# A change to a kernel

A Trainium2 kernel in raw Bass. Each change is traced through the code before it is run; then its result is given, and at the end why.

## The inputs

From the reference program:

~~~python
kernel_name = 'mk_gnn_resnorm_d2_gnn_r8_e57a64'
~~~

The reference program's inputs, by name, type and shape:

~~~text
x: float32 [12500, 64]
src: int32 [400000]
dst: int32 [400000]
L0_gnn_W1: float32 [128, 64]
L0_gnn_b1: float32 [64]
L0_gnn_W2: float32 [64, 64]
L0_gnn_b2: float32 [64]
L1_gnn_W: float32 [64, 256]
L1_gnn_att_src: float32 [1, 4, 64]
L1_gnn_att_dst: float32 [1, 4, 64]
L1_gnn_bias: float32 [64]
~~~

## The kernel

This version passes the check below. Parts that the changes do not touch are left out, as marked.

~~~python
import concourse.bass as bass
from concourse import mybir
from contextlib import ExitStack
N, E, D, H = 12500, 400000, 64, 4
P = 128
NB = -(-N // P)
LAST = N - (NB - 1) * P
TG = 8
GE = TG * P
GS = 8
TS = TG * GS
NT = E // P
NG = -(-E // GE)
NS = -(-NG // GS)
G = NS * GS
T = G * TG
EP = T * P
XW = D + 1 + H
UW = H * (D + 1)
YW = UW + H + 1
BIG = 2.0 ** 100
STEPS = G + NB - 1
PAST = GS + 3
BF = 3 * D
PADNODE = 1000000
NC = -(-NT // P)
RL = NT - (NC - 1) * P
NU = -(-NC // 4)
NCH = 7
BC = NB // NCH
LN_OPS = 7
EPS = 1e-5
def build(nc, x, src, dst, W1, b1, W2, b2, W, att_src, att_dst, bias, out, q_dram, x_dram, srcT_dram,
          dstT_dram, dst_dram):
    f32, i32, bf16 = mybir.dt.float32, mybir.dt.int32, mybir.dt.bfloat16
    ALU, ACT, AX = mybir.AluOpType, mybir.ActivationFunctionType, mybir.AxisListType
    ds = bass.ds
    ctx = ExitStack()
    with ctx:
        def sb(name, shape, dt=f32):
            return ctx.enter_context(nc.sbuf_tensor(name, shape, dt))
        def sem(name):
            return ctx.enter_context(nc.semaphore(name))
# ... lines 44 to 46 left out
        S = sb("S", [P, 4 * TG, P], bf16)
        ST = sb("ST", [P, TG, P], bf16)
        Y = sb("Y", [P, TG, YW])
# ... lines 50 to 66 left out
        adst = sb("adst", [P, NB, H])
        adp = sb("adp", [P, NB, 3, H], bf16)
        Mx = sb("Mx", [P, NB, H])
        adx = sb("adx", [P, TG, H])
        zz = sb("zz", [P, 2, TG, H])
# ... lines 72 to 74 left out
        nz = sb("nz", [P, 3, H])
# ... lines 76 to 78 left out
        ee = sb("ee", [P, 2, H])
        Tm = sb("Tm", [P, H, D + 1])
# ... lines 81 to 99 left out
        pu = ctx.enter_context(nc.psum_tensor("pu", [P, 2 * 512], f32))
        ps = [ctx.enter_context(nc.psum_tensor(f"ps{i}", [P, 512], f32)) for i in range(6)]
        ps += [pu[:, 0:512], pu[:, 512:1024]]
        x0 = state[:, 0:NB * D].rearrange("p (b d) -> p b d", d=D)
        pq = state[:, NB * D:4 * NB * D].bitcast(bf16).rearrange("p (b k c) -> p b k c", k=3, c=2 * D)
# ... lines 105 to 114 left out
        h1T = rowA[:, 0:4 * P].rearrange("p (t e) -> p t e", e=P)
        Sf = S[:, 2 * TG:4 * TG, :].rearrange("p t n -> p (t n)").bitcast(f32).rearrange("p (t n) -> p t n", n=P)
        rows_i = big[:, 0:NC * P].bitcast(i32)
        rows_f = big[:, NC * P:2 * NC * P]
# ... lines 119 to 130 left out
        LAGS = [{"rel": 0, "S": 0, "stp0": 0, "stp1": 0, "sts0": 0, "sts1": 0, "z0": 0, "z1": 0, "az0": 0,
                 "az1": 0, "h0": 1, "h1": 1, "htp0": 1, "htp1": 1, "hts0": 1, "hts1": 1, "z2": 1, "az2": 1,
                 "h2": 2, "hi": 2, "rest": 2, "mid": 2, "lo": 3, "U": 3, "acc": 4},
                {"rel": 0, "S": 0, "stp0": 0, "stp1": 0, "sts0": 0, "sts1": 0, "ad": 0, "adx": 1, "zz": 1,
                 "lz": 1, "dw": 1, "w": 1, "sf0": 1, "sf1": 2, "y0": 2, "y1": 2, "U0": 2, "U1": 2, "nz": 3,
                 "nl": 3, "np": 3, "mnew": 3, "dd": 3, "e": 3, "mb": 3, "tm": 3, "old": 3, "acc": 4}]
        L = [{n: sem(f"l{l}_{n}") for n in LAGS[l]} for l in range(2)]
        class Turn:
            def __init__(self, eng, l, sn, r=0, b=0, tail=-1):
                self.eng, self.l, self.sn, self.r, self.b, self.tail = eng, l, sn, r, b, tail
                self.values = {}
            def has(self, lag):
                return lag > self.tail
            def after(self, stage, back):
                if back not in self.values:
                    value = self.sn + (PAST + 1 - back)
                    self.values[back] = value if isinstance(value, int) else self.eng.snap(value)
                self.eng.wait_ge(L[self.l][stage], self.values[back])
        class Past:
            def __init__(self, eng, name, n, top):
                self.eng, self.top = eng, top
                self.regs = [eng.alloc_register(f"{name}{j}") for j in range(n)]
                for x in self.regs:
                    eng.reg_mov(x, 0)
            def back(self, n):
                return self.eng.snap(self.regs[n - 1], min_val=0, max_val=self.top)
            def push(self, value):
                for a, b in zip(self.regs[::-1], self.regs[-2::-1]):
                    self.eng.reg_mov(a, b)
                self.eng.reg_mov(self.regs[0], value)
        def tails(eng, l, turn):
            for k in range(4):
                turn(Turn(eng, l, STEPS + k, tail=k))
        def prime(eng, l, names):
            for n in names.split():
                eng.sem_inc(L[l][n], PAST - LAGS[l][n])
# ... lines 167 to 179 left out
        def supers(eng, body):
            with eng.Fori(0, NS // 2) as q:
                body(q * 2, q, 0)
                body(q * 2 + 1, q, 1)
            if NS % 2:
                body(NS - 1, NS // 2, 0)
        def apart(eng):
            eng.sem_inc(idle, 1)
        def steps(eng, l, i, first, turn):
            apart(eng)
            with eng.Fori(0, GS) as r:
                g = i * GS + r
                b0 = eng.snap(first, min_val=0, max_val=NB - 1)
                b1 = eng.value_load(Bt[0:1, ds(g + (GS + 1), 1)], min_val=0, max_val=NB - 1)
                with eng.Fori(b0, b1 + 1) as b:
                    turn(Turn(eng, l, eng.snap(g + b), r, b))
                eng.reg_mov(first, b1)
        def first_block(eng, name):
            first = eng.alloc_register(name)
            eng.reg_mov(first, eng.value_load(Bt[0:1, GS:GS + 1], min_val=0, max_val=NB - 1))
            return first
        @block.sync
        def _(sp):
# ... lines 203 to 212 left out
            sp.dma_start(wsb[:, :], W[:, :]).then_inc(s["load"], 16)
            sp.dma_start(attb[:, 0, :], att_src.rearrange("a h d -> a (h d)").to_broadcast([D, H * D])
                         ).then_inc(s["load"], 16)
            sp.dma_start(attb[:, 1, :], att_dst.rearrange("a h d -> a (h d)").to_broadcast([D, H * D])
                         ).then_inc(s["load"], 16)
            sp.dma_start(dst_dram[0:E].rearrange("(a c) -> a c", a=16),
# ... lines 219 to 234 left out
                def chunk(i, q, half):
                    sp.wait_ge(gdone, i + (l * NS + 1))
                    sp.dma_start(idx[:, half, :], srcT_dram[:, ds(i * TS, TS)]).then_inc(idx_in[half], 16)
                    sp.wait_ge(free_d, i + (l * NS + 1))
                    sp.dma_start(dstc[:, half, :], dstT_dram[:, ds(i * TS, TS)]).then_inc(dst_in[half], 16)
                    if l:
                        sp.wait_ge(sgv, i * 4 + 1)
                        for h in range(H):
                            sp.dma_start(rowD[h * GS:(h + 1) * GS, :],
                                         dst_dram[ds(i * (GS * GE), GS * GE)].rearrange("(g e) -> g e", g=GS)
                                         ).then_inc(row_in, 16)
# ... lines 246 to 278 left out
                def gathers(i, q, half):
                    n = q + 1 + (0 if l == 0 else (NS - NS // 2 if half == 0 else NS // 2))
                    pool.wait_ge(idx_in[half], n * 16)
                    gone = pool.value_load(Bt[0:1, ds(i * GS, 1)], min_val=0, max_val=NB - 1)
                    pool.wait_ge(L[l]["y1" if l else "z1"], i * GS + gone + (PAST - GS))
                    apart(pool)
                    for t in range(TS):
                        o = (g1 if l else g0r)[:, half * TS + t, :]
                        nc.gpsimd.indirect_dma_start(
                            o, None, x_dram if l else q_dram,
                            bass.IndirectOffsetOnAxis(ap=idx[:, half, t:t + 1], axis=0)
                        ).then_inc(gath[l][half], 16)
                supers(pool, gathers)
        @block.vector
        def _(dve):
            v = nc.vector
            count = [0]
            def link(ins):
                count[0] += 1
                ins.then_inc(vch, 1)
                dve.wait_ge(vch, count[0])
# ... lines 300 to 325 left out
            for k in range(2):
                link(v.tensor_tensor(attb[:, k, :], attb[:, k, :], wsb[:, :], ALU.mult))
                link(v.tensor_reduce(va[:, k * H:(k + 1) * H],
                                     attb[:, k, :].rearrange("p (h d) -> p h d", h=H), AX.X, ALU.add))
            link(v.tensor_copy(b2r[:, 1, :].rearrange("p (t d) -> p t d", d=D),
                               b2r[:, 0:1, 0:D].to_broadcast([1, TG, D])))
            link(v.tensor_copy(b2p[:, 0, :], b2r[:, 1, :]))
            link(v.tensor_tensor(b2r[:, 1, :], b2r[:, 1, :], b2p[:, 0, :], ALU.subtract))
# ... lines 334 to 344 left out
                def part(n):
                    return pq[:, ds(k * 2, 2), n, :]
                def split(n, ins):
                    ins.then_inc(spl, 1)
                    dve.wait_ge(spl, k * 3 + n)
# ... lines 350 to 353 left out
            def hv(ap, h):
                return ap[:, h * 4:(h + 1) * 4, :]
            def onehot(k, half, buf):
                k.after("S", 1)
                v.tensor_scalar(rel[:, :], dstc[:, half, ds(k.r * TG, TG)], blk[:, ds(k.b, 1)], None,
                                ALU.subtract).then_inc(L[k.l]["rel"], 1)
                k.after("rel", 0)
                v.tensor_tensor(S[:, ds(buf, TG), :], iota[:, :].unsqueeze(1).to_broadcast([P, TG, P]),
                                rel[:, :].unsqueeze(2).to_broadcast([P, TG, P]),
                                ALU.is_equal).then_inc(L[k.l]["S"], 1)
            blocks = Past(dve, "block", 4, NB - 1)
            def turn0(half):
                m = L[0]
                def turn(k):
                    if k.has(4):
                        b = blocks.back(4 - max(k.tail, 0))
                        k.after("U", 4)
                        k.after("acc", 5)
                        v.tensor_tensor(x0[:, ds(b, 1), :], x0[:, ds(b, 1), :],
                                        ps[6][:, 0:D].unsqueeze(1), ALU.add).then_inc(m["acc"], 1)
                    if k.has(3):
                        k.after("mid", 3)
                        v.tensor_tensor(h2p[:, 2, :], h2, h2p[:, 1, :], ALU.subtract).then_inc(m["lo"], 1)
                    if k.has(0):
                        onehot(k, half, (k.sn % 4) * TG)
                    elif k.has(3):
                        k.after("lo", 3)
                    if k.has(1):
                        for h in range(2):
                            k.after(f"az{h}", 1)
                            v.tensor_tensor(hv(h1, h), ps[4 + h][:, 0:256].rearrange("p (t d) -> p t d", d=D),
                                            hv(az1, h), ALU.max).then_inc(m[f"h{h}"], 1)
                    if k.has(2):
                        k.after("az2", 2)
                        v.tensor_tensor(h2, ps[7][:, :], az2, ALU.max).then_inc(m["h2"], 1)
                        k.after("hi", 2)
                        v.tensor_tensor(h2, h2, h2p[:, 0, :], ALU.subtract).then_inc(m["rest"], 1)
                    if k.has(0):
                        blocks.push(k.b)
                return turn
            first0 = first_block(dve, "first0")
            def steps0(i, q, half):
                dve.wait_ge(dst_in[half], (q + 1) * 16)
                steps(dve, 0, i, first0, turn0(half))
                dve.sem_inc(free_d, 1)
# ... lines 399 to 410 left out
            def norm(first, y, o):
                base = first
                with dve.Fori(0, NCH) as c:
# ... lines 414 to 417 left out
                    def lk(ins):
                        k[0] += 1
                        ins.then_inc(lnv, 1)
                        dve.wait_ge(lnv, c * LN_OPS + (base * NCH * LN_OPS + k[0]))
                    lk(v.tensor_reduce(mm, yy, AX.X, ALU.add))
                    lk(v.tensor_scalar(mm, mm, 1.0 / D, None, ALU.mult))
                    lk(v.tensor_tensor(yy, yy, mm.unsqueeze(2).to_broadcast([P, BC, D]), ALU.subtract))
                    lk(v.tensor_tensor(ln_t, yy, yy, ALU.mult))
                    lk(v.tensor_reduce(vv, ln_t, AX.X, ALU.add))
                    v.tensor_scalar(vv, vv, 1.0 / D, EPS, ALU.mult, ALU.add).then_inc(lna, 1)
                    dve.wait_ge(lna, c * 2 + (base * 2 * NCH + 2))
                    apart(dve)
                    lk(v.reciprocal(vv, vv))
                    lk(v.tensor_tensor(o(c), yy, vv.unsqueeze(2).to_broadcast([P, BC, D]), ALU.mult))
            norm(0, lambda c: x0[:, ds(c * BC, BC), :], lambda c: x1[:, ds(c * BC, BC), 0:D])
            with dve.Fori(0, NB // 2) as k:
# ... lines 434 to 437 left out
                v.tensor_copy(x1[:, ds(k * 2, 2), D + 1:XW], pv[:, :, 0:H]).then_inc(tab1["v"], 1)
                v.tensor_copy(adst[:, ds(k * 2, 2), :], pv[:, :, H:2 * H]).then_inc(tab1["v"], 1)
            dve.wait_ge(tab1["v"], 2 * (NB // 2) + 1)
            link(v.tensor_copy(adp[:, :, 0, :], adst[:, :, :]))
            link(v.tensor_tensor(Mx[:, :, :], adst[:, :, :], adp[:, :, 0, :], ALU.subtract))
            link(v.tensor_copy(adp[:, :, 1, :], Mx[:, :, :]))
            link(v.tensor_tensor(adp[:, :, 2, :], Mx[:, :, :], adp[:, :, 1, :], ALU.subtract))
            link(v.tensor_tensor(Mx[:, :, :], x1[:, :, D + 1:XW], adst[:, :, :], ALU.add))
            link(v.scalar_tensor_tensor(Mx[:, :, :], Mx[:, :, :], 0.2, Mx[:, :, :], ALU.mult, ALU.max))
            for h in range(H):
                link(v.tensor_copy(acc[:, :, h, :], x1[:, :, 0:D + 1]))
            link(v.memset(S[:, :, :], 0.0))
            link(v.memset(rowR[:, 0:1], -BIG))
            link(v.memset(rowR[:, GE:GE + 1], -BIG))
            link(v.memset(ps[2][:, :], 0.0))
            link(v.memset(ps[6][:, :], 0.0))
# ... lines 454 to 457 left out
            link(v.memset(wb[:, :, :], 0.0))
            link(v.memset(Tm[:, :, :], 0.0))
            prime(dve, 1, "rel S adx zz lz dw y0 y1 nz nl np mnew dd old acc")
            dve.sem_inc(clean, 1)
            def maxima(i, q, half):
                def lk(n, ins):
                    ins.then_inc(dvs, 1)
                    dve.wait_ge(dvs, i * 8 + n)
                dve.wait_ge(row_in, i * (16 * H) + 16 * H)
                lk(1, v.tensor_tensor(rowR[:, 1:GE], rowD[:, 1:GE], rowD[:, 0:GE - 1], ALU.not_equal))
                lk(2, v.tensor_scalar(rowR[:, 1:GE], rowR[:, 1:GE], -BIG, None, ALU.mult))
                dve.wait_ge(gath[1][half], q * (16 * TS) + 16 * TS)
                dve.sem_inc(gdone, 1)
# ... lines 471 to 475 left out
                for h in range(2):
                    lk(3 + h, v.tensor_tensor_scan(rowF[:, h * 512:h * 512 + 512],
                                                   rowR[:, h * 512:h * 512 + 512], ps[3 + h][0:32, :],
                                                   -BIG if h == 0 else rowF[:, 511:512], ALU.add, ALU.max))
                rowM = rowD[:, :].bitcast(f32)
                v.tensor_tensor_scan(rowM[:, ::-1], rowR[:, 1:GE + 1][:, ::-1], rowF[:, ::-1],
                                     -BIG, ALU.add, ALU.max).then_inc(sgv, 1)
                dve.wait_ge(sgv, i * 4 + 3)
                v.tensor_scalar(rowF[0:GS, :], rowR[0:GS, 1:GE + 1], -1.0, None, ALU.is_lt).then_inc(sgv, 1)
                dve.wait_ge(sgp, i * 2 + 2)
                own = ds(half * TS, TS)
                pm = ps[5][:, 0:TG * 32].rearrange("p (j h g) -> p j h g", j=TG, h=H)
                for h in range(H):
                    a = v.tensor_copy(edgeM[:, own, h].rearrange("p (g j) -> p j g", j=TG), pm[:, :, h, :])
                lk(5, a)
                fl = ps[5][:, 256:256 + TG * GS].rearrange("p (j g) -> p j g", j=TG)
                lk(6, v.tensor_copy(edgeE[:, own, H].rearrange("p (g j) -> p j g", j=TG), fl))
                lk(7, v.tensor_tensor(edgeE[:, own, 0:H], edgeM[:, own, :],
                                      edgeE[:, own, H:H + 1].to_broadcast([P, TS, H]), ALU.mult))
                lk(8, v.tensor_scalar(edgeE[:, own, H].rearrange("p (g j) -> p j g", j=TG), fl, BIG, None,
                                      ALU.mult))
                dve.sem_inc(sgv, 1)
            tiles = Past(dve, "tile", 2, 2 * TS - TG)
            blocks1 = Past(dve, "blk", 4, NB - 1)
            def weigh(k, h, at):
                k.after(f"U{h}", 3)
                rows = slice(h * 4, h * 4 + 4)
                v.tensor_tensor(Y[:, rows, 0:UW].rearrange("p t (h d) -> p t h d", h=H),
                                g1[:, ds(at + h * 4, 4), 0:D + 1].unsqueeze(2).to_broadcast([P, 4, H, D + 1]),
                                wb[:, rows, :].unsqueeze(3).to_broadcast([P, 4, H, D + 1]),
                                ALU.mult).then_inc(L[1][f"y{h}"], 1)
            def turn1(half):
                m = L[1]
                def turn(k):
                    t = max(k.tail, 0)
                    if k.has(2):
                        at = tiles.back(2 - t)
                        k.after("w", 2)
                        weigh(k, 0, at)
                    if k.has(4):
                        ab = acc[:, ds(blocks1.back(4 - t), 1), :, :].rearrange("p b h d -> p (b h) d")
                        k.after("tm", 4)
                        v.tensor_tensor(ab, ab, Tm[:, :, :], ALU.add).then_inc(m["acc"], 1)
                    if k.has(1):
                        here = tiles.back(1)
                        k.after("ad", 1)
                        v.tensor_reduce(adx[:, :, :],
                                        ps[2][:, 0:TG * 3 * H].rearrange("p (t k h) -> p t h k", k=3, h=H),
                                        AX.X, ALU.add).then_inc(m["adx"], 1)
                        k.after("adx", 1)
                        v.tensor_tensor(zz[:, 0], g1[:, ds(here, TG), D + 1:XW], adx[:, :, :], ALU.add)
                        v.tensor_tensor(zz[:, 1], edgeM[:, ds(here, TG), :], adx[:, :, :], ALU.add
                                        ).then_inc(m["zz"], 1)
                        zf = zz[:, :, :, :].rearrange("p a t h -> p (a t h)")
                        k.after("zz", 1)
                        v.scalar_tensor_tensor(lz[:, :, :, :].rearrange("p a t h -> p (a t h)"), zf, 0.2, zf,
                                               ALU.mult, ALU.max).then_inc(m["lz"], 1)
                        k.after("lz", 1)
                        v.tensor_tensor(dw[:, :, :], lz[:, 0], lz[:, 1], ALU.subtract).then_inc(m["dw"], 1)
                    if k.has(0):
                        k.after("sf1", 2)
                        onehot(k, half, (k.sn % 2) * TG)
                    if k.has(3):
                        b = blocks1.back(3 - t)
                        mb = Mx[:, ds(b, 1), :]
                        bank = ((k.sn + 1) % 2) * 512 + UW
                        k.after("U1", 3)
                        k.after("mb", 4)
                        v.tensor_tensor(nz[:, 0:1, :], pu[:, ds(bank, H)].unsqueeze(1), adst[:, ds(b, 1), :],
                                        ALU.add).then_inc(m["nz"], 1)
                        k.after("nz", 3)
                        v.scalar_tensor_tensor(nz[:, 1, :], nz[:, 0, :], 0.2, nz[:, 0, :], ALU.mult, ALU.max
                                               ).then_inc(m["nl"], 1)
                        k.after("nl", 3)
                        v.scalar_tensor_tensor(nz[:, 2, :], pu[:, ds(bank + H, 1)].to_broadcast([P, H]), -BIG,
                                               nz[:, 1, :], ALU.add, ALU.add).then_inc(m["np"], 1)
                        k.after("np", 3)
                        v.tensor_tensor(mnew[:, :].unsqueeze(1), nz[:, 2:3, :], mb, ALU.max
                                        ).then_inc(m["mnew"], 1)
                        k.after("mnew", 3)
                        v.tensor_tensor(dd[:, 0:1, :], mb, mnew[:, :].unsqueeze(1), ALU.subtract)
                        v.tensor_tensor(dd[:, 1, :], nz[:, 2, :], mnew[:, :], ALU.subtract).then_inc(m["dd"], 1)
                    if k.has(2):
                        weigh(k, 1, at)
                    if k.has(3):
                        ab = acc[:, ds(b, 1), :, :].rearrange("p b h d -> p (b h) d")
                        k.after("e", 3)
                        v.tensor_tensor(ab, ab, ee[:, 0, :].unsqueeze(2).to_broadcast([P, H, D + 1]), ALU.mult
                                        ).then_inc(m["old"], 1)
                    if k.has(0):
                        tiles.push(k.r * TG + half * TS)
                        blocks1.push(k.b)
                return turn
            first1 = first_block(dve, "first1")
            def steps1(i, q, half):
                maxima(i, q, half)
                dve.wait_ge(dst_in[half], (q + 1 + (NS - NS // 2 if half == 0 else NS // 2)) * 16)
                steps(dve, 1, i, first1, turn1(half))
                dve.sem_inc(free_d, 1)
            supers(dve, steps1)
            tails(dve, 1, turn1(0))
            dve.wait_ge(L[1]["acc"], STEPS + PAST)
            link(v.tensor_scalar(Mx[:, :, :], acc[:, :, :, D], 1e-16, None, ALU.add))
            link(v.reciprocal(Mx[:, :, :], Mx[:, :, :]))
            link(v.tensor_scalar(Mx[:, :, :], Mx[:, :, :], 1.0 / H, None, ALU.mult))
            link(v.memset(ones[:, :], 1.0))
            o2 = Y[:, 0:2, 0:H * D].rearrange("p t (h d) -> p t h d", h=H)
            with dve.Fori(0, NB // 2) as k:
                dve.wait_ge(fin["m"], k + 1)
                for t in range(2):
                    a = v.tensor_tensor(o2[:, t], acc[:, ds(k * 2 + t, 1), :, 0:D].rearrange("p b h d -> p (b h) d"),
                                        Mx[:, ds(k * 2 + t, 1), :].rearrange("p b h -> p (b h)").unsqueeze(2)
                                        .to_broadcast([P, H, D]), ALU.mult)
                a.then_inc(fin["st"], 1)
                dve.wait_ge(fin["m"], k + 2)
                v.tensor_tensor(x1[:, ds(k * 2, 2), 0:D], x1[:, ds(k * 2, 2), 0:D],
                                ps[6][:, 0:2 * D].rearrange("p (b d) -> p b d", b=2), ALU.add).then_inc(fin["v"], 1)
            dve.wait_ge(fin["v"], NB // 2 + 1)
            norm(1, lambda c: x1[:, ds(c * BC, BC), 0:D], lambda c: x1[:, ds(c * BC, BC), 0:D])
        @block.tensor
        def _(pe):
            t_ = nc.tensor
            pe.wait_ge(s["idn"], 2)
            for k in range(2):
                pe.wait_ge(s["rf"], k + 1)
                for c in range(NC):
                    n = P if c < NC - 1 else RL
                    u, j = k * NU + c // 4, c % 4
                    if j == 0 and u >= 2:
                        pe.wait_ge(s["rc"], u - 1)
                    last = t_.transpose(ps[u % 2][:, j * P:j * P + n], rows_f[0:n, c * P:c * P + P],
                                        ident[0:n, 0:n])
                    if j == 3 or c == NC - 1:
                        last.then_inc(s["rt"], 1)
            pe.wait_ge(s["load"], 11 * 16)
            with pe.Fori(0, NB // 2) as k:
                pe.wait_ge(tab0["st"], k + 1)
                for j in range(2):
                    last = t_.transpose(ps[4][0:D + 1, j * P:j * P + P], st2[:, j, :], ident[:, :])
                last.then_inc(tab0["tp"], 1)
                pe.wait_ge(tab0["tc"], k + 1)
                pe.wait_ge(tab0["v"], k + 1)
                for j in range(2):
                    last = t_.matmul(ps[5][:, j * 2 * D:(j + 1) * 2 * D], stT[:, j, :], w1[:, :],
                                     start=True, stop=True)
                last.then_inc(tab0["m"], 1)
            pe.wait_ge(s["bt"], 2)
            def transposes(k, buf):
                k.after("S", 0)
                hot = S[:, ds(buf, TG), :]
                for h in range(2):
                    k.after(f"sts{h}", 1)
                    o = ps[h][:, 0:2 * P].bitcast(bf16)
                    for t in range(4):
                        last = t_.transpose(o[:, t * P:t * P + P], hot[:, h * 4 + t, :], identb[:, :])
                    last.then_inc(L[k.l][f"stp{h}"], 1)
            def turn0(half):
                m = L[0]
                def turn(k):
                    if k.has(3):
                        buf = ((k.sn + 1) % 4) * TG
                        hot = S[:, ds(buf, TG), :]
                        k.after("lo", 3)
                        for t in range(TG):
                            for j in range(3):
                                last = t_.matmul(ps[6][:, 0:D],
                                                 hot[:, t, :],
                                                 h2p[:, j, t * D:t * D + D], start=(t + j == 0),
                                                 stop=(t == TG - 1 and j == 2))
                        last.then_inc(m["U"], 1)
                    if k.has(0):
                        transposes(k, (k.sn % 4) * TG)
                    if k.has(1):
                        for h in range(2):
                            k.after(f"h{h}", 1)
                            k.after(f"hts{h}", 2)
                            for j in range(2):
                                last = t_.transpose(ps[2 + h][:, j * P:j * P + P],
                                                    h1[:, h * 4 + 2 * j:h * 4 + 2 * j + 2, :]
                                                    .rearrange("p t d -> p (t d)"), ident[:, :])
                            last.then_inc(m[f"htp{h}"], 1)
                    if k.has(0):
                        for h in range(2):
                            k.after(f"sts{h}", 0)
                            for j in range(3):
                                t_.matmul(ps[4 + h][:, 0:256], identb[:, :],
                                          g0[:, ds(k.r * TG + (half * TS + 4 * h), 4), j, :], start=(j == 0),
                                          stop=False, skip_group_check=True)
                            for t in range(4):
                                for j in range(3):
                                    last = t_.matmul(ps[4 + h][:, t * D:t * D + D], ST[:, h * 4 + t, :],
                                                     pq[:, ds(k.b, 1), j, 0:D], start=False,
                                                     stop=(t == 3 and j == 2), skip_group_check=True)
                            last.then_inc(m[f"z{h}"], 1)
                    if k.has(1):
                        k.after("h2", 2)
                        t_.matmul(ps[7][:, :], onesb[:, :], b2q[:, :], start=True, stop=False,
                                  skip_group_check=True)
                        for j in range(4):
                            if j % 2 == 0:
                                k.after(f"hts{j // 2}", 1)
                            last = t_.matmul(ps[7][:, j * P:j * P + P], h1T[:, j, :], w2d[:, :], start=False,
                                             stop=(j == 3), skip_group_check=True)
                        last.then_inc(m["z2"], 1)
                return turn
            first0 = first_block(pe, "pe_first0")
            def steps0(i, q, half):
                pe.wait_ge(gath[0][half], q * (16 * TS) + 16 * TS)
                pe.sem_inc(gdone, 1)
                steps(pe, 0, i, first0, turn0(half))
            pe.wait_ge(s["b2in"], 16)
            pe.wait_ge(s["idb"], 1)
            prime(pe, 0, "stp0 stp1 htp0 htp1 z0 z1 U z2")
            pe.sem_inc(gdone, 2)
            pe.wait_ge(clean, 1)
            supers(pe, steps0)
            tails(pe, 0, turn0(0))
            with pe.Fori(0, NB // 2) as k:
                pe.wait_ge(tab1["st"], k + 1)
                apart(pe)
                for j in range(2):
                    last = t_.transpose(ps[4][0:D, j * P:j * P + P], st2[:, j, 0:D], ident[:, :])
                last.then_inc(tab1["tp"], 1)
                pe.wait_ge(tab1["tc"], k + 1)
                pe.wait_ge(tab1["v"], k * 2 + 1)
                for j in range(2):
                    last = t_.matmul(ps[5][:, j * 2 * H:(j + 1) * 2 * H], stT[0:D, j, :], va[:, :], start=True, stop=True)
                last.then_inc(tab1["m"], 1)
            def turns(i):
                pe.wait_ge(sgv, i * 4 + 2)
                apart(pe)
                for j in range(TG):
                    last = t_.transpose(ps[3 + j // 4][0:32, (j % 4) * P:(j % 4) * P + P], edgeA[:, j, :], ident[:, :])
                last.then_inc(sgp, 1)
                rowM = rowD[:, :].bitcast(f32)
                pe.wait_ge(sgv, i * 4 + 4)
                apart(pe)
                for j in range(TG):
                    t_.transpose(ps[5][:, j * 32:j * 32 + 32], rowM[:, j * P:(j + 1) * P], ident[0:32, 0:32])
                for j in range(TG):
                    last = t_.transpose(ps[5][:, 256 + j * GS:256 + j * GS + GS],
                                        rowF[0:GS, j * P:(j + 1) * P], ident[0:GS, 0:GS])
                last.then_inc(sgp, 1)
            def sums(k, h):
                k.after(f"sf{h}", 2)
                k.after(f"y{h}", 2)
                for t in range(h * 4, h * 4 + 4):
                    last = t_.matmul(pu[:, ds((k.sn % 2) * 512, YW)], Sf[:, t, :], Y[:, t, :], start=(t == 0),
                                     stop=(t == 7))
                last.then_inc(L[1][f"U{h}"], 1)
            def turn(k):
                if k.has(2):
                    k.after("tm", 4)
                    sums(k, 0)
                if k.has(0):
                    transposes(k, (k.sn % 2) * TG)
                if k.has(0):
                    dests = adp[:, ds(k.b, 1), :, :].rearrange("p b k h -> p (b k h)")
                    k.after("adx", 1)
                    for h in range(2):
                        k.after(f"sts{h}", 0)
                        for t in range(h * 4, h * 4 + 4):
                            last = t_.matmul(ps[2][:, t * 3 * H:(t + 1) * 3 * H], ST[:, t, :], dests,
                                             start=True, stop=True)
                    last.then_inc(L[1]["ad"], 1)
                if k.has(2):
                    sums(k, 1)
            first1 = first_block(pe, "pe_first1")
            def steps1(i, q, half):
                turns(i)
                steps(pe, 1, i, first1, turn)
            prime(pe, 1, "stp0 stp1 ad U0 U1")
            pe.wait_ge(clean, 2)
            supers(pe, steps1)
            tails(pe, 1, turn)
            pe.wait_ge(s["wf"], 16 * (H + 1))
            with pe.Fori(0, NB // 2) as k:
                pe.wait_ge(fin["st"], k + 1)
                for j in range(2):
                    for u in range(2):
                        last = t_.transpose(ps[4][:, (j * 2 + u) * P:(j * 2 + u + 1) * P],
                                            Y[:, j, u * P:u * P + P], ident[:, :])
                last.then_inc(fin["tp"], 1)
                pe.wait_ge(fin["tc"], k + 1)
                pe.wait_ge(fin["v"], k + 1)
                for j in range(2):
                    o = ps[6][:, j * D:j * D + D]
                    t_.matmul(o, Sf[:, j * 2, :], wf[:, 0, :], start=True, stop=False)
                    t_.matmul(o, Sf[:, j * 2 + 1, :], wf[:, 1, :], start=False, stop=False)
                    last = t_.matmul(o, ones[:, :], biasr[:, :], start=False, stop=True)
                last.then_inc(fin["m"], 1)
        @block.scalar
        def _(act):
            a_ = nc.scalar
            with nc.allow_non_contiguous_dma(reason="one destination per group"):
                act.dma_start(Bt[0:1, GS:GS + NG], dst.rearrange("(g e) -> g e", e=64)[0::GE // 64, 0:1]
                              .rearrange("g e -> e g")).then_inc(s["b_ld"], 16)
            for k, a in enumerate((src, dst)):
                if k:
                    act.wait_ge(s["rf"], 1)
                act.dma_start(rows_i[:, 0:(NC - 1) * P].rearrange("p (c e) -> p c e", e=P),
                              a[0:(NC - 1) * P * P].rearrange("(c p e) -> p c e", p=P, e=P)
                              ).then_inc(s["rows_in"], 16)
                act.dma_start(rows_i[0:RL, (NC - 1) * P:NC * P],
                              a[(NC - 1) * P * P:E].rearrange("(p e) -> p e", e=P)).then_inc(s["rows_in"], 16)
            for k, table in enumerate((srcT, dstT)):
                for q in range(NU):
                    act.wait_ge(s["rt"], k * NU + q + 1)
                    n = min(4 * P, NT - q * 4 * P)
                    a_.copy(table[:, q * 4 * P:q * 4 * P + n], ps[(k * NU + q) % 2][:, 0:n]).then_inc(s["rc"], 1)
            def copied(m, rows):
                with act.Fori(0, NB // 2) as k:
                    act.wait_ge(m["tp"], k + 1)
                    a_.copy(stT[0:rows, :, :], ps[4][0:rows, 0:2 * P].rearrange("p (a b) -> p a b", a=2)
                            ).then_inc(m["tc"], 1)
            copied(tab0, D + 1)
            act.wait_ge(s["bt"], 2)
            def to_sbuf(k):
                for h in range(2):
                    k.after(f"stp{h}", 0)
                    a_.copy(ST[:, h * 4:h * 4 + 4, :],
                            ps[h][:, 0:2 * P].bitcast(bf16).rearrange("p (t n) -> p t n", t=4)
                            ).then_inc(L[k.l][f"sts{h}"], 1)
            def turn0(k):
# ... lines 800 to 802 left out
                if k.has(2):
                    k.after("U", 3)
                    k.after("h2", 2)
                    a_.copy(h2p[:, 0, :], h2).then_inc(m["hi"], 1)
                if k.has(1):
                    for h in range(2):
                        k.after(f"htp{h}", 1)
                        a_.copy(h1T[:, h * 2:h * 2 + 2, :], ps[2 + h][:, 0:2 * P].rearrange("p (t n) -> p t n", t=2)
                                ).then_inc(m[f"hts{h}"], 1)
                if k.has(2):
                    k.after("rest", 2)
                    a_.copy(h2p[:, 1, :], h2).then_inc(m["mid"], 1)
                if k.has(0):
                    for h in range(2):
                        k.after(f"z{h}", 0)
                        a_.mul(az1[:, h * 4:h * 4 + 4, :],
                               ps[4 + h][:, 0:256].rearrange("p (t d) -> p t d", d=D), 0.01
                               ).then_inc(m[f"az{h}"], 1)
                if k.has(1):
                    k.after("z2", 1)
                    a_.mul(az2, ps[7][:, :], 0.01).then_inc(m["az2"], 1)
            first0 = first_block(act, "act_first0")
            def steps0(i, q, half):
                steps(act, 0, i, first0, turn0)
            prime(act, 0, "sts0 sts1 hts0 hts1 az0 az1 az2 hi mid")
            act.wait_ge(clean, 1)
            supers(act, steps0)
            tails(act, 0, turn0)
            def roots(base):
                with act.Fori(0, NCH) as c:
                    act.wait_ge(lna, c * 2 + (base * 2 * NCH + 1))
                    vv = var[:, ds(c * BC, BC)]
                    a_.activation(vv, vv, ACT.Sqrt).then_inc(lna, 1)
            roots(0)
            copied(tab1, D)
            act_tiles = Past(act, "act_tile", 2, 2 * TS - TG)
            act_blocks = Past(act, "act_block", 3, NB - 1)
            def ends(k, h, back):
                k.after(f"U{h}", back + 1)
                at = act_tiles.back(back - max(k.tail, 0))
                a_.copy(Y[:, h * 4:h * 4 + 4, UW:YW], edgeE[:, ds(at + h * 4, 4), :])
                a_.copy(Sf[:, h * 4:h * 4 + 4, :], S[:, ds(((k.sn + back) % 2) * TG + 4 * h, 4), :]
                        ).then_inc(L[1][f"sf{h}"], 1)
            def turn1(half):
                m = L[1]
                def turn(k):
                    if k.has(2):
                        ends(k, 1, 2)
                    if k.has(1):
                        ends(k, 0, 1)
                    if k.has(3):
                        k.after("dd", 3)
                        a_.activation(ee[:, :, :], dd[:, :, :], ACT.Exp).then_inc(m["e"], 1)
                        b = act_blocks.back(3 - max(k.tail, 0))
                        a_.copy(Mx[:, ds(b, 1), :], mnew[:, :].unsqueeze(1)).then_inc(m["mb"], 1)
                    if k.has(0):
                        to_sbuf(k)
                    if k.has(1):
                        k.after("y1", 2)
                        a_.activation(wb[:, :, :], dw[:, :, :], ACT.Exp).then_inc(m["w"], 1)
                    if k.has(3):
                        k.after("old", 3)
                        for h in range(H):
                            a = a_.activation(Tm[:, h, :], pu[:, ds(((k.sn + 1) % 2) * 512 + h * (D + 1), D + 1)],
                                              ACT.Copy, scale=ee[:, 1, h:h + 1])
                        a.then_inc(m["tm"], 1)
                    if k.has(0):
                        act_tiles.push(k.r * TG + half * TS)
                        act_blocks.push(k.b)
                return turn
            first1 = first_block(act, "act_first1")
            def steps1(i, q, half):
                a_.activation(warm[:, 1:2], warm[:, 0:1], ACT.Exp)
                steps(act, 1, i, first1, turn1(half))
            prime(act, 1, "sts0 sts1 w sf0 sf1 e mb tm")
            act.wait_ge(clean, 2)
            act.wait_ge(sgv, 5)
            supers(act, steps1)
            tails(act, 1, turn1(0))
            with act.Fori(0, NB // 2) as k:
                act.wait_ge(fin["tp"], k + 1)
                a_.copy(Sf[:, 0:4, :], ps[4][:, :].rearrange("p (t n) -> p t n", t=4)).then_inc(fin["tc"], 1)
            roots(1)
_IN = ["x", "src", "dst", "L0_gnn_W1", "L0_gnn_b1", "L0_gnn_W2", "L0_gnn_b2", "L1_gnn_W", "L1_gnn_att_src",
       "L1_gnn_att_dst", "L1_gnn_bias"]
def kernel(**inputs):
    import numpy as _np
    import concourse.bacc as _bacc
    from concourse import mybir as _mybir
    from concourse.bass_utils import run_bass_kernel_spmd as _run
    nc = _bacc.Bacc("TRN2", target_bir_lowering=False, num_devices=1)
    f32, i32 = _mybir.dt.float32, _mybir.dt.int32
    arrays, args = {}, []
    for name in _IN:
        a = _np.ascontiguousarray(inputs[name])
        arrays["in_" + name] = a
        args.append(nc.dram_tensor("in_" + name, a.shape, _mybir.dt.from_np(a.dtype), kind="ExternalInput").ap())
    args.append(nc.dram_tensor("out_0", (N, D), f32, kind="ExternalOutput").ap())
    for name, shape, dt in (("q_dram", (NB * P, BF), _mybir.dt.bfloat16), ("x_dram", (NB * P, XW), f32),
                            ("srcT_dram", (P, T), i32), ("dstT_dram", (P, T), f32), ("dst_dram", (EP,), i32)):
        args.append(nc.dram_tensor(name, shape, dt, kind="Internal").ap())
# ... lines 904 to 907 left out
~~~

## The check

Each version is built for the chip and then run in the instruction-level simulator with its race detector on. The run must end, and the outputs must be finite and agree with the reference within bounds. A version can fail by a data race, a semaphore race, a deadlock, NaN or inf, wrong values, a read of memory that it has not written, or a refusal by the build. The simulator fills memory that was never written with NaN and refuses most reads of bytes that still belong to an earlier tile. The race detector takes semaphore waits and drains, with what follows from them, as order. Queue order serves between TensorE's matmuls and transposes, except in the row-tile case below; on another engine it does not order a compute instruction's write after an earlier compute instruction's read, whatever the distance. It also counts as data races, when nothing orders them, two engines on one PSUM bank and 32-partition quadrant, reads included; two matmuls from different row tiles of one tiling mode into one bank and quadrant; and two Pool instructions in which different Q7 cores both read or both write the same 16 partitions, the cores being counted from each operand's start partition. A wait on an engine's compute instruction covers its earlier compute instructions. Most reads of SBUF or PSUM bytes last written under another tensor's name are refused, padding included.

## Change 1, to the kernel above

~~~diff
--- before.py
+++ after.py
@@ -514,47 +514,53 @@
                         weigh(k, 0, at)
                     if k.has(4):
                         ab = acc[:, ds(blocks1.back(4 - t), 1), :, :].rearrange("p b h d -> p (b h) d")
+                        k.after("old", 4)
                         k.after("tm", 4)
                         v.tensor_tensor(ab, ab, Tm[:, :, :], ALU.add).then_inc(m["acc"], 1)
                     if k.has(1):
                         here = tiles.back(1)
+                        zf = zz[:, :, :, :].rearrange("p a t h -> p (a t h)")
                         k.after("ad", 1)
                         v.tensor_reduce(adx[:, :, :],
                                         ps[2][:, 0:TG * 3 * H].rearrange("p (t k h) -> p t h k", k=3, h=H),
                                         AX.X, ALU.add).then_inc(m["adx"], 1)
+                    if k.has(3):
+                        b = blocks1.back(3 - t)
+                        mb = Mx[:, ds(b, 1), :]
+                        ends = pu[:, ds(((k.sn + 1) % 2) * 512, YW)]
+                        k.after("U1", 3)
+                        v.tensor_tensor(nz[:, 0:1, :], ends[:, UW:UW + H].unsqueeze(1), adst[:, ds(b, 1), :],
+                                        ALU.add).then_inc(m["nz"], 1)
+                    if k.has(1):
                         k.after("adx", 1)
                         v.tensor_tensor(zz[:, 0], g1[:, ds(here, TG), D + 1:XW], adx[:, :, :], ALU.add)
                         v.tensor_tensor(zz[:, 1], edgeM[:, ds(here, TG), :], adx[:, :, :], ALU.add
                                         ).then_inc(m["zz"], 1)
-                        zf = zz[:, :, :, :].rearrange("p a t h -> p (a t h)")
+                    if k.has(3):
+                        k.after("nz", 3)
+                        v.scalar_tensor_tensor(nz[:, 1, :], nz[:, 0, :], 0.2, nz[:, 0, :], ALU.mult, ALU.max
+                                               ).then_inc(m["nl"], 1)
+                    if k.has(1):
                         k.after("zz", 1)
                         v.scalar_tensor_tensor(lz[:, :, :, :].rearrange("p a t h -> p (a t h)"), zf, 0.2, zf,
                                                ALU.mult, ALU.max).then_inc(m["lz"], 1)
+                    if k.has(3):
+                        k.after("nl", 3)
+                        v.scalar_tensor_tensor(nz[:, 2, :], ends[:, UW + H:YW].to_broadcast([P, H]), -BIG,
+                                               nz[:, 1, :], ALU.add, ALU.add).then_inc(m["np"], 1)
+                    if k.has(1):
                         k.after("lz", 1)
                         v.tensor_tensor(dw[:, :, :], lz[:, 0], lz[:, 1], ALU.subtract).then_inc(m["dw"], 1)
-                    if k.has(0):
-                        k.after("sf1", 2)
-                        onehot(k, half, (k.sn % 2) * TG)
                     if k.has(3):
-                        b = blocks1.back(3 - t)
-                        mb = Mx[:, ds(b, 1), :]
-                        bank = ((k.sn + 1) % 2) * 512 + UW
-                        k.after("U1", 3)
-                        k.after("mb", 4)
-                        v.tensor_tensor(nz[:, 0:1, :], pu[:, ds(bank, H)].unsqueeze(1), adst[:, ds(b, 1), :],
-                                        ALU.add).then_inc(m["nz"], 1)
-                        k.after("nz", 3)
-                        v.scalar_tensor_tensor(nz[:, 1, :], nz[:, 0, :], 0.2, nz[:, 0, :], ALU.mult, ALU.max
-                                               ).then_inc(m["nl"], 1)
-                        k.after("nl", 3)
-                        v.scalar_tensor_tensor(nz[:, 2, :], pu[:, ds(bank + H, 1)].to_broadcast([P, H]), -BIG,
-                                               nz[:, 1, :], ALU.add, ALU.add).then_inc(m["np"], 1)
                         k.after("np", 3)
                         v.tensor_tensor(mnew[:, :].unsqueeze(1), nz[:, 2:3, :], mb, ALU.max
                                         ).then_inc(m["mnew"], 1)
                         k.after("mnew", 3)
                         v.tensor_tensor(dd[:, 0:1, :], mb, mnew[:, :].unsqueeze(1), ALU.subtract)
                         v.tensor_tensor(dd[:, 1, :], nz[:, 2, :], mnew[:, :], ALU.subtract).then_inc(m["dd"], 1)
+                    if k.has(0):
+                        k.after("sf1", 2)
+                        onehot(k, half, (k.sn % 2) * TG)
                     if k.has(2):
                         weigh(k, 1, at)
                     if k.has(3):
@@ -716,19 +722,19 @@
                     last = t_.transpose(ps[5][:, 256 + j * GS:256 + j * GS + GS],
                                         rowF[0:GS, j * P:(j + 1) * P], ident[0:GS, 0:GS])
                 last.then_inc(sgp, 1)
-            def sums(k, h):
-                k.after(f"sf{h}", 2)
-                k.after(f"y{h}", 2)
+            def sums(k, h, back):
+                k.after(f"sf{h}", back)
+                k.after(f"y{h}", back)
+                bank = pu[:, ds(((k.sn + back) % 2) * 512, YW)]
                 for t in range(h * 4, h * 4 + 4):
-                    last = t_.matmul(pu[:, ds((k.sn % 2) * 512, YW)], Sf[:, t, :], Y[:, t, :], start=(t == 0),
+                    last = t_.matmul(bank, Sf[:, t, :], Y[:, t, :], start=(t == 0),
                                      stop=(t == 7))
                 last.then_inc(L[1][f"U{h}"], 1)
             def turn(k):
-                if k.has(2):
-                    k.after("tm", 4)
-                    sums(k, 0)
                 if k.has(0):
                     transposes(k, (k.sn % 2) * TG)
+                if k.has(2):
+                    sums(k, 1, 2)
                 if k.has(0):
                     dests = adp[:, ds(k.b, 1), :, :].rearrange("p b k h -> p (b k h)")
                     k.after("adx", 1)
@@ -738,14 +744,16 @@
                             last = t_.matmul(ps[2][:, t * 3 * H:(t + 1) * 3 * H], ST[:, t, :], dests,
                                              start=True, stop=True)
                     last.then_inc(L[1]["ad"], 1)
-                if k.has(2):
-                    sums(k, 1)
+                if k.has(1):
+                    k.after("tm", 3)
+                    sums(k, 0, 1)
             first1 = first_block(pe, "pe_first1")
             def steps1(i, q, half):
                 turns(i)
                 steps(pe, 1, i, first1, turn)
             prime(pe, 1, "stp0 stp1 ad U0 U1")
             pe.wait_ge(clean, 2)
+            sums(Turn(pe, 1, -1), 0, 1)
             supers(pe, steps1)
             tails(pe, 1, turn)
             pe.wait_ge(s["wf"], 16 * (H + 1))
@@ -848,24 +856,24 @@
                 def turn(k):
                     if k.has(2):
                         ends(k, 1, 2)
-                    if k.has(1):
-                        ends(k, 0, 1)
                     if k.has(3):
                         k.after("dd", 3)
                         a_.activation(ee[:, :, :], dd[:, :, :], ACT.Exp).then_inc(m["e"], 1)
                         b = act_blocks.back(3 - max(k.tail, 0))
                         a_.copy(Mx[:, ds(b, 1), :], mnew[:, :].unsqueeze(1)).then_inc(m["mb"], 1)
+                    if k.has(3):
+                        k.after("e", 3)
+                        for h in range(H):
+                            a = a_.activation(Tm[:, h, :], pu[:, ds(((k.sn + 1) % 2) * 512 + h * (D + 1), D + 1)],
+                                              ACT.Copy, scale=ee[:, 1, h:h + 1])
+                        a.then_inc(m["tm"], 1)
+                    if k.has(1):
+                        ends(k, 0, 1)
                     if k.has(0):
                         to_sbuf(k)
                     if k.has(1):
                         k.after("y1", 2)
                         a_.activation(wb[:, :, :], dw[:, :, :], ACT.Exp).then_inc(m["w"], 1)
-                    if k.has(3):
-                        k.after("old", 3)
-                        for h in range(H):
-                            a = a_.activation(Tm[:, h, :], pu[:, ds(((k.sn + 1) % 2) * 512 + h * (D + 1), D + 1)],
-                                              ACT.Copy, scale=ee[:, 1, h:h + 1])
-                        a.then_inc(m["tm"], 1)
                     if k.has(0):
                         act_tiles.push(k.r * TG + half * TS)
                         act_blocks.push(k.b)
~~~

### Trace

1. The diff, hunk by hunk.
- Vector `turn1`: adds `k.after("old", 4)` before the `Tm` add; moves `zf` up; interleaves the `nz`/`nl`/`np` chain (lag 3) with the `adx`/`zz`/`lz`/`dw` chain (lag 1); drops `k.after("mb", 4)`; names the bank slice `ends`; moves `onehot` after `dd`.
- Tensor `sums`: gains `back`, which sets the waits on `sf{h}`, `y{h}` and the bank of `pu`.
- Tensor `turn`: `sums(k, 1, 2)` now follows the transposes; `sums(k, 0, 1)` runs last, under `has(1)`, after `k.after("tm", 3)`.
- Tensor setup: adds `sums(Turn(pe, 1, -1), 0, 1)` before `supers(pe, steps1)`.
- Scalar `turn1`: the `Tm` block moves up behind `e`, waits on `e` instead of `old`; `ends(k, 0, 1)` moves below it.

2. Counting rule. `after(stage, back)` waits for `sn + PAST + 1 - back`, with `PAST = GS + 3 = 11`. `prime` sets a semaphore to `PAST - LAGS`. A stage of lag n handles item sn - n at turn sn, and leaves 11 + (sn - n) + 1. So the wait means that item sn - back has passed the stage. The diff leaves `LAGS` alone: `sf0` 1, `y0` 2, `U0` 2, `tm` 3, `e` 3, `old` 3.

3. Vector chain: does the earlier `nz` read of `pu` meet a Tensor write in the same bank? At turn sn it reads bank (sn+1)%2 for item sn-3, after `U1` of item sn-3. The next write to that bank is item sn-1's `sums(…, 0, 1)`, at Tensor turn sn, behind `tm` of item sn-3. `tm` waits in order behind `e`, which waits for `dd`, which lies after `np` in the Vector chain. The bank reads on both engines thus precede that write. This closes by `k.after("tm", 3)`. Scalar's `Tm` read and Vector's `np` read of that bank are ordered too: Scalar waits `dd` first.

4. Dropped `mb` wait: does `mnew` overwrite bytes Scalar still reads, or does the `Mx` read precede Scalar's write of the same block? Scalar's turn issues the `Mx` copy, then the `Tm` activations with `then_inc(tm)`. Vector now does `k.after("tm", 4)` for item sn-4 before the `nz` chain, at the same turn. By the check's rule a wait on a compute instruction covers the engine's earlier compute instructions, so the `mb` copy is covered. At turn 0 this needs `tm` 8, and it is primed to 11 - 3 = 8. That closes.

5. Moved `Tm`: does dropping Scalar's `old` wait let `Tm` be overwritten while Vector still adds it? Scalar's next `Tm` write, at turn sn, waits `e` item sn-3, which follows `dd` of that turn, and Vector's `dd` lies after the add of item sn-4 in its turn. A wait on `dd` covers that add. The added `old` wait orders the scaled `acc` write before the add. That closes as well.

6. `U0` counting with the new place. Prime gives 9. The prelude adds one, giving 10, for item -2. Turn sn of `sums(k, 0, 1)` then gives 11 + sn, the count for item sn-1. Over STEPS + 1 turns it ends at STEPS + 11, as `PAST` requires. The count itself is right.

7. The prelude's own waits. `Turn(pe, 1, -1)` has sn = -1, so `after("sf0", 1)` waits for -1 + 11 + 1 - 1 = 10. Scalar's `prime` sets `sf0` to 11 - 1 = 10: met. `after("y0", 1)` also waits for 10. Vector's `prime` sets `y0` to 11 - 2 = 9: one short. Who supplies the tenth?

8. The printed increments of `y0` are that prime and `weigh(k, 0, at)`, `then_inc(L[1][f"y{h}"], 1)`. `weigh` runs inside `turn1`. Its first call is Vector turn 0, reached through `steps1(0)`, which first runs `maxima(i, q, half)`. Part of `maxima` is left out (lines 471-475), but the printed `dve.wait_ge(sgp, i * 2 + 2)` demands `sgp` at 2 for i = 0.

9. Who raises `sgp`? The printed increments are the two `last.then_inc(sgp, 1)` in Tensor's `turns(i)`. `turns(0)` runs in `steps1`, from `supers(pe, steps1)`, which stands after the prelude in Tensor's stream. The prelude's `pe.wait_ge` on `y0` holds that stream.

10. Could another engine break the loop? Scalar stands at `act.wait_ge(sgv, 5)`, and the last `sgv` step of `maxima(0)`, `dve.sem_inc(sgv, 1)`, comes after the `sgp` wait. Scalar's turns never touch `y0` anyway. Sync and Pool increment neither `y0` nor `sgp` in printed lines. So Tensor waits for `y0` 10 from Vector turn 0, and Vector waits for `sgp` 2 from Tensor's `turns(0)`.

11. Does the same cycle recur at a super boundary, were the prelude absent? At Tensor turn sn `sums(k, 0, 1)` waits `y0` of item sn-1, value sn + 11. Vector reaches that value only at turn sn+1 (11 - 2 + sn + 2). If sn is the last turn of super i, Vector must first finish `maxima(i + 1)`, which needs `turns(i + 1)`, queued behind the waiting `sums`. The same mutual wait holds there. In mid-super it closes, with `U0` counted as in step 6: Vector turn sn+1's `weigh` 0 needs only `w` of item sn-1 and `U0` of item sn-2, both available.

12. Does a fault come sooner? Up to the prelude layer 0 and the tables are untouched; `sums` only builds operands `Sf` and `Y` in SBUF and a `pu` slice, as before, and its matmuls cannot start. `Sf` and `Y` values therefore never matter there.

13. Weighing. The reordered chains in steps 3 to 5 close. The certain fault on every schedule is the cycle of steps 7 to 9: `y0` stands at 9, the prelude asks for 10, and the only producer sits behind `sgp`, which Tensor raises afterwards. The forecast is a hang at the start of layer 1.

Verdict before the run: it deadlocks (chance of passing: 2 in 100).

### Result

The version deadlocked.

~~~text
DeadlockException: Deadlock detected!
simulate(): machine quiescent with 22 timeline(s) still parked — deadlock:
  Core 0: DVE waits for PE, PE waits for DVE.
  The program has branches, so an instruction said to be still to come may never run.
  Core 0: DVE is stuck at I-2284 (TensorScalarPtr, kernel.py:477): sg_pe (Sem185) is 0 and must be >= 1. PE I-4495 (Matmult, kernel.py:714) would add 1, but comes 15 instructions after I-4471, where PE is stuck; 5 more instructions would add to it.
  Core 0: PE is stuck at I-4471 (Matmult, kernel.py:730): l1_y0 (Sem168) is 9 and must be >= 10. DVE I-2367 (TensorTensor, kernel.py:503) would add 1, but comes 33 instructions after I-2284, where DVE is stuck; 4 more instructions would add to it.
  Core 0: ACT is stuck at I-5465 (RegisterMove, just before kernel.py:883): sg_dve (Sem186) is 2 and must be >= 5. DVE I-2278 (TensorCopy, kernel.py:473) adds 1 on each pass of its loop, and DVE is stuck in that loop at I-2284; 11 more instructions would add to it.
  Core 0: SP is stuck at I-6
~~~

## Trying a fix

Steps 7 to 9 name this cycle: PE's parked line has `l1_y0` at 9 of 10, DVE's has `sg_pe` at 0 of 1. Removing only the prelude leaves step 11's cycle, so `sums(k, 0, 1)` must return to lag 2, where `y0` precedes the next `maxima`.

~~~diff
--- before.py
+++ after.py
@@ -732,4 +732,7 @@
                 last.then_inc(L[1][f"U{h}"], 1)
             def turn(k):
+                if k.has(2):
+                    k.after("tm", 4)
+                    sums(k, 0, 2)
                 if k.has(0):
                     transposes(k, (k.sn % 2) * TG)
@@ -745,7 +748,4 @@
                                              start=True, stop=True)
                     last.then_inc(L[1]["ad"], 1)
-                if k.has(1):
-                    k.after("tm", 3)
-                    sums(k, 0, 1)
             first1 = first_block(pe, "pe_first1")
             def steps1(i, q, half):
@@ -754,5 +754,4 @@
             prime(pe, 1, "stp0 stp1 ad U0 U1")
             pe.wait_ge(clean, 2)
-            sums(Turn(pe, 1, -1), 0, 1)
             supers(pe, steps1)
             tails(pe, 1, turn)
~~~

Tensor turn sn now needs `y0` only of item sn-2, which Vector gives in turn sn, before any later `maxima`. `U0` starts at 9 and gains STEPS + 2, ending at STEPS + 11. The earlier second half needs `sf1` and `y1` of item sn-2, neither of which needs this turn's `ad`. The reordered Vector and Scalar chains stay and run for the first time; a race hidden there is the remaining risk, though their `dd`, `e`, `tm` and `old` waits appear to close. Chance of passing: 90 in 100.

The patched version passed the check.

The run confirms that with `sums(k, 0, 2)` back under `has(2)` and the prelude gone, the cycle is broken and the kernel passes; it was not run on a chip. This cures the fault. It gives up the early first-half sums; the Vector and Scalar reorderings and the second-half sums ahead of `ad` stay, tested only together. The cause's "must return to lag 2" is too strong: giving `y0` a turn earlier is another possible place, not tried.

## Why change 1 failed

A wait in an in-order queue can be met only if its missing increment does not depend on work queued behind it. By the code's own counts the prelude's wait on `y0` does depend on such work. Before the change, `sums(k, 0)` stood under `has(2)` with back 2. Turn sn asked for sn + 10, which Vector reaches in turn sn, after `turns(i)` and before `maxima(i + 1)`.

A chip would hang too: the Trainium skill's page on debugging hangs lists unsatisfiable semaphore waits as a cause.

The trace in hindsight. Steps 7 to 9 decided it. One false statement: step 10 says "Vector waits for `sgp` 2 from Tensor's `turns(0)`". The message has DVE at `sg_pe` ≥ 1, at I-2284, earlier than the printed `dve.wait_ge(sgp, i * 2 + 2)`; the first increment in `turns(0)` would release it. The wait for 1 lies among the left-out lines of `maxima`, and step 8 rested on the printed wait; the cycle is unchanged. Step 10's statement on Sync and Pool also covers printed lines only. Step 11's second cycle is right by recount, not run; the patched version lacks it. The patched version keeps the Vector and Scalar edits, so its pass supports steps 4 and 5. Step 3's `k.after("tm", 3)` was not run through; the patched version waits with `k.after("tm", 4)` instead.

To carry over. When a software-pipeline stage moves a turn earlier, compare each wait's value with the primed count, then find which turn supplies the missing increment. Check at the prelude and at every outer-loop boundary that this turn does not need work queued behind the wait.
